# A change to a kernel

A Trainium2 kernel in raw Bass. Each change is traced through the code before it is run; then its result is given, and at the end why.

## The inputs

From the reference program:

~~~python
kernel_name = 'mk_gps_d1_gnn_r8_930cc9'
~~~

The reference program's inputs, by name, type and shape:

~~~text
x: float32 [1250, 512]
src: int32 [41250]
dst: int32 [41250]
edge_weight: float32 [41250]
L0_gnn_W: float32 [512, 512]
L0_gnn_alpha: float32 []
L0_mix_W_qkv: float32 [512, 1536]
L0_mix_random_matrix: float32 [64, 32]
L0_mix_W_out: float32 [512, 512]
L0_mix_b_out: float32 [512]
L0_ffn_gate_w: float32 [8, 512]
L0_ffn_gate_b: float32 [8]
L0_ffn_w1: float32 [8, 512, 2048]
L0_ffn_b1: float32 [8, 2048]
L0_ffn_w2: float32 [8, 2048, 512]
L0_ffn_b2: float32 [8, 512]
~~~

## The kernel

This version passes the check below. Parts that the changes do not touch are left out, as marked.

~~~python
from contextlib import ExitStack
import concourse.bass as bass
from concourse import mybir
ALU = mybir.AluOpType
ACT = mybir.ActivationFunctionType
AX_X = mybir.AxisListType.X
F32 = mybir.dt.float32
F32R = mybir.dt.float32r
BF16 = mybir.dt.bfloat16
I32 = mybir.dt.int32
U32 = mybir.dt.uint32
P = 128
class Chain:
    def __init__(self, eng, sem):
        self.eng, self.sem, self.n = eng, sem, 0
    def __call__(self, ins):
        ins.then_inc(self.sem, 1)
        self.n += 1
        self.eng.wait_ge(self.sem, self.n)
class Region:
    def __init__(self, nc, start):
        self.nc, self.at = nc, -(-start // 32) * 32
    def __call__(self, name, shape, dt=F32):
        t = self.nc.alloc_sbuf_tensor_at(name, shape, dt, offset=self.at)
        size = mybir.dt.size(dt)
        for n in shape[1:]:
            size *= n
        self.at += -(-size // 32) * 32
        assert self.at <= self.nc.sbuf_usable_end, (name, self.at, self.nc.sbuf_usable_end)
        return t
def ds(start, size):
    return bass.ds(start, size)
def gps_layer(nc, x, src, dst, edge_weight, gnn_W, gnn_alpha, W_qkv, R_feat, W_out, b_out,
              gate_w, gate_b, w1, b1, w2, b2, out):
    N, D = x.shape
    E = src.shape[0]
    HD, FD = R_feat.shape
    NH = D // HD
    NE, _, HID = w1.shape
    TOPK = 2
    CAP = int(1.2 * N / NE)
    EPS = 1e-5
    TP = 125
    T = N // TP
    KD = D // P
    NF = NH * FD
    assert T * TP == N and TOPK == 2
    GC, WIN = 5, 26
    GE = GC * P
    FULL = E // GE
    TAIL = E - FULL * GE
    KEYS = T * WIN
    RING = 2
    PSR = 3
    GPI = 6
    TURNS = -(-E // (GE * GPI))
    G = TURNS * GPI
    assert GPI % RING == 0 and GPI % PSR == 0 and TURNS == T + 1 and 0 < TAIL and FULL < G
    NWIN = -(-N // WIN)
    AW = max(NWIN * WIN, N + WIN)
    SLOTS = 188
    SB = 96
    BLOCKS = (slice(0, SB), slice(SB, SLOTS))
    ROWS = 2 * SB
    TRASH = NE * ROWS
    HT = HID // P
    CH = 4
    NCH = HT // CH
    NP = 2 * NCH
    WR = 4
    LEAD = WR - 1
    assert SLOTS >= CAP and CH == KD and WR == NCH
    xg_rows = nc.dram_tensor("xg_rows", (TRASH + TOPK * N, D), F32, kind="Internal").ap()
    y_rows = nc.dram_tensor("y_rows", (NE * ROWS, D), F32, kind="Internal").ap()
    ctx = ExitStack()
    with ctx:
        def sem(name):
            return ctx.enter_context(nc.semaphore(name))
        bank = [ctx.enter_context(nc.psum_tensor(f"bank{i}", [P, 512], F32)) for i in range(8)]
        keep = Region(nc, nc.sbuf_base)
        X = keep("X", [TP, T + 1, D])
        ident = keep("ident", [P, P])
        ones_f = keep("ones_f", [P, 1])
        ones_b = keep("ones_b", [TP, TP], BF16)
# ... lines 85 to 99 left out
        gath_idx = keep("gath_idx", [TP, TOPK * T], U32)
        comb_w = keep("comb_w", [TP, TOPK * T])
        graph = Region(nc, keep.at)
        A = graph("A", [TP, T, AW])
# ... lines 104 to 117 left out
        KV = graph("KV", [P, 2, 260])
        shared = graph.at
        H_hi = graph("H_hi", [TP, T, D], F32R)
        QT = graph("QT", [P, 2, N])
        Wo_hi = Region(nc, graph.at)("Wo_hi", [P, KD, D], F32R)
        xnT = graph("xnT", [P, KD, TP])
        V = graph("V", [TP, D])
# ... lines 125 to 181 left out
        moe = Region(nc, keep.at)
# ... lines 183 to 186 left out
        flat = [TP, T * NE]
        mx = moe("mx", [TP, T])
        ex = moe("ex", shp)
        sm = moe("sm", [TP, 2, T])
        pr = moe("pr", shp)
        cmp_gt = moe("cmp_gt", [TP, T * NE, NE])
        cmp_eq = moe("cmp_eq", [TP, T * NE, NE])
        lower_e = moe("lower_e", [TP, NE, NE])
        rank = moe("rank", flat)
        is_k = moe("is_k", [TP, TOPK, T * NE])
        routed = moe("routed", flat)
        wm = moe("wm", flat)
        bits = moe("bits", [TP, 3, NE], I32)
        thr = moe("thr", [TP, NE], I32)
        next_bits = moe("next_bits", [TP, 3, NE], I32)
        cand = moe("cand", [TP, 3, NE], I32)
        next_cand = moe("next_cand", [TP, 3, NE], I32)
        over = moe("over", [TP, 3, T * NE], BF16)
        n_over = moe("n_over", [TP, 3, NE])
        grown = moe("grown", [TP, 3, NE])
        more = moe("more", [TP, NE], I32)
        above = moe("above", flat, BF16)
        tied = moe("tied", flat, BF16)
        room = moe("room", [TP, 2, NE])
        fits = moe("fits", [TP, 2, T * NE])
        sel = moe("sel", flat, BF16)
        first_row = moe("first_row", flat)
        slot = moe("slot", [TP, 2, T * NE])
        p_sel = moe("p_sel", flat)
        trash = moe("trash", [TP, TOPK * T])
        pick = moe("pick", [TP, 3, TOPK, T * NE])
        sel_k = moe("sel_k", [TP, 2, TOPK * T])
        slot_k = moe("slot_k", [TP, TOPK * T])
# ... lines 220 to 223 left out
        em = Region(nc, over_)
        xg = em("xg", [SB, 2, D])
        xgT = em("xgT", [P, KD, 2 * SLOTS], F32R)
        yT = em("yT", [P, KD, SLOTS])
        y_cross = em("y_cross", [P, KD, SLOTS])
        y = em("y", [SB, 2, D])
        hid = em("hid", [P, HT, 2 * SLOTS], F32R)
        pre = em("pre", [P, 4, SLOTS])
        gel = em("gel", [P, 4, SLOTS])
        cm = Region(nc, keep.at)
        got = cm("got", [TP, 4, TOPK, D])
        part = cm("part", [TP, 4, D])
        res = cm("res", [TP, 4, D])
        rows_zeroed = sem("rows_zeroed"); edges_in = sem("edges_in"); x_in = sem("x_in")
        qk_in = sem("qk_in"); r_in = sem("r_in"); g_in = sem("g_in"); v_in = sem("v_in")
        small_in = sem("small_in"); wo_in = sem("wo_in"); bo_in = sem("bo_in")
        ident_made = sem("ident_made"); consts_made = sem("consts_made"); A_step = sem("A_step")
        xg_zeroed = sem("xg_zeroed")
# ... lines 242 to 257 left out
        x2_ready = sem("x2_ready")
        std2_done = sem("std2_done"); rstd2_ready = sem("rstd2_ready"); xn2_ready = sem("xn2_ready"); xn2_kept = sem("xn2_kept")
        xn2T_out = sem("xn2T_out"); xn2T_ready = sem("xn2T_ready"); gate_out = sem("gate_out"); lg_ready = sem("lg_ready")
        route_consts = sem("route_consts"); route_step = sem("route_step"); exp_ready = sem("exp_ready")
        over_ready = sem("over_ready"); over_out = sem("over_out"); srch_step = sem("srch_step")
        mask_ready = sem("mask_ready"); rank_out = sem("rank_out"); idx_ready = sem("idx_ready")
        scattered = sem("scattered")
        raw_in = [sem(f"raw_in{i}") for i in range(WR)]
        w_hi_ready = sem("w_hi_ready"); w_lo_ready = sem("w_lo_ready"); w_end_hi = sem("w_end_hi"); w_end_ready = sem("w_end_ready"); piece_out = sem("piece_out")
        xg_in = sem("xg_in"); xgT_out = sem("xgT_out"); x_hi_ready = sem("x_hi_ready"); x_lo_ready = sem("x_lo_ready")
        hid_out = sem("hid_out"); pre_ready = sem("pre_ready"); hid_hi_ready = sem("hid_hi_ready")
        hid_lo_ready = sem("hid_lo_ready"); gelu_done = sem("gelu_done"); y_cross_ready = sem("y_cross_ready"); yT_ready = sem("yT_ready")
        y_out = sem("y_out"); y_ready = sem("y_ready"); y_stored = sem("y_stored")
        got_in = [sem(f"got_in{i}") for i in range(4)]
        part_ready = sem("part_ready"); res_ready = sem("res_ready")
        stored = [sem(f"stored{i}") for i in range(4)]
        EDGE_STEPS, EXP_AT, GEN_STEPS, SRCH, ROUNDS, ROUNDS_TURN = 8, 2, 8, 8, 15, 5
        S_QKT, S_EDGE = 0, 2 * KD
        S_MAP = S_EDGE + 7
        S_GT = S_MAP + 4
        S_SMALL = S_GT + KD
        N_SETUP = S_SMALL + 1
        block = ctx.enter_context(nc.Block())
        def bc(ap, shape):
            return ap.to_broadcast(shape)
        def row3(t):
            return t[:, :].rearrange("g (c p) -> g c p", c=GC)
        @block.sync
        def _(sp):
            sp.wait_ge(rows_zeroed, 1)
            for row, vec in ((row_src, src), (row_dst, dst), (row_w, edge_weight)):
                sp.dma_start(row[0:FULL, :], vec[0:FULL * GE].rearrange("(g e) -> g e", e=GE)).then_inc(edges_in, 16)
                sp.dma_start(row[FULL:FULL + 1, 0:TAIL], vec[FULL * GE:E].rearrange("(a e) -> a e", a=1)).then_inc(edges_in, 16)
            sp.dma_start(raw_qk[:], W_qkv[:, 0:2 * D].rearrange("(k p) n -> p k n", p=P)).then_inc(qk_in, 16)
            sp.wait_ge(consts_made, 1)
            for j in range(2):
                sp.dma_start(Rbd[j * HD:(j + 1) * HD, j * FD:(j + 1) * FD], R_feat).then_inc(r_in, 16)
            for p in (slice(0, 112), slice(112, TP)):
                sp.dma_start(X[p, 0:T, :], x.rearrange("(t p) d -> p t d", p=TP)[p]).then_inc(x_in, 16)
            sp.dma_start(raw_g[:], gnn_W.rearrange("(k p) n -> p k n", p=P)).then_inc(g_in, 16)
            sp.dma_start(Wcat[:, :, D:2 * D], W_qkv[:, 2 * D:3 * D].rearrange("(k p) n -> p k n", p=P)).then_inc(v_in, 16)
            sp.dma_start(Wo[:], W_out.rearrange("(k p) n -> p k n", p=P)).then_inc(wo_in, 16)
            sp.dma_start(bo_all[:], b_out.partition_broadcast(TP)).then_inc(bo_in, 16)
            sp.dma_start(xg_rows[0:TRASH, :].rearrange("(b p) d -> p b d", p=SB),
                         bc(zero_rows[:, :].unsqueeze(1), [SB, TRASH // SB, D])).then_inc(xg_zeroed, 16)
            sp.wait_ge(x2_ready, T)
            def load_piece(e, c):
                if c < NCH:
                    part = w1[ds(e, 1), :, c * 512:(c + 1) * 512].rearrange("e (k p) h -> p (e k) h", p=P)
                else:
                    part = w2[ds(e, 1), (c - NCH) * 512:(c - NCH + 1) * 512, :].rearrange("e (j p) d -> p (e j) d", p=P)
                sp.dma_start(raw[:, c % WR], part).then_inc(raw_in[c % WR], 16)
            def load_xg(e):
                sp.dma_start(xg[:], xg_rows[ds(e * ROWS, ROWS), :].rearrange("(c p) d -> p c d", p=SB)).then_inc(xg_in, 16)
            def store_y(e):
                sp.wait_ge(y_ready, 2 * e + 4)
                sp.dma_start(y_rows[ds(e * ROWS, ROWS), :].rearrange("(c p) d -> p c d", p=SB), y[:]).then_inc(y_stored, 16)
            def expert(e, first, last_one):
                if not last_one:
                    sp.wait_ge(xgT_out, e * 2 + 2)
                    load_xg(e + 1)
                for c in range(NP):
                    ahead = c + LEAD + WR
                    if not last_one or ahead < NP:
                        sp.wait_ge(w_lo_ready, e * NP + (c + LEAD + 1))
                        sp.wait_ge(w_end_ready, e * NP + (c + LEAD + 1))
                        load_piece(e + ahead // NP, ahead % NP)
                    if c == 1 and not first:
                        store_y(e - 1)
            for c in range(WR):
                load_piece(0, c)
            sp.wait_ge(scattered, 16 * TOPK * T)
            sp.wait_ge(xg_zeroed, 16)
            load_xg(0)
            for c in range(LEAD):
                sp.wait_ge(w_lo_ready, c + 1)
                sp.wait_ge(w_end_ready, c + 1)
                load_piece(0, WR + c)
            expert(0, True, False)
            with sp.Fori(1, NE - 1) as e:
                expert(e, False, False)
            expert(NE - 1, False, True)
            store_y(NE - 1)
            for t in range(T):
                sp.wait_ge(res_ready, t + 1)
                sp.dma_start(out[t * TP:(t + 1) * TP, :], res[:, t % 4, :]).then_inc(stored[t % 4], 16)
            for i in range(4):
                sp.wait_ge(stored[i], 16 * len(range(i, T, 4)))
        @block.gpsimd
        def _(pool):
# ... lines 348 to 355 left out
            g.memset(Rbd[:], 0.0).then_inc(consts_made, 1)
            pool.wait_ge(consts_made, 1)
            g.affine_select(out=ident[:], in_=ident[:], compare_op=ALU.not_equal, fill=1.0, base=0,
                            pattern=[[-1, P]], channel_multiplier=1).then_inc(ident_made, 1)
# ... lines 360 to 370 left out
            g.memset(tri_b[:], 1.0).then_inc(consts_made, 1)
            pool.wait_ge(consts_made, 3)
            g.affine_select(out=tri_b[:], in_=tri_b[:], compare_op=ALU.is_gt, fill=0.0, base=0,
                            pattern=[[1, TP]], channel_multiplier=-1).then_inc(consts_made, 1)
            g.memset(A[:], 0.0).then_inc(A_step, 1)
            def distances(gi, s):
                g.tensor_tensor(away[:, s], bc(iota_k[:, :].unsqueeze(1), [P, GC, KEYS]),
                                bc(col_key[:, ds(gi, 1), :].rearrange("p a c -> p (a c)").unsqueeze(2), [P, GC, KEYS]),
                                ALU.subtract).then_inc(away_ready, 1)
            pool.wait_ge(act_setup, S_MAP)
            for s in range(RING):
                distances(s, s)
            with pool.Fori(1, G // RING) as n:
                for s in range(RING):
                    pool.wait_ge(key_ready, n * RING + (s + 1 - RING))
                    distances(n * RING + s, s)
            pool.wait_ge(x2_ready, T)
            g.memset(lower_e[:], 1.0).then_inc(route_consts, 1)
            pool.wait_ge(route_consts, 1)
            g.affine_select(out=lower_e[:], in_=lower_e[:], compare_op=ALU.is_gt, fill=0.0, base=0,
                            pattern=[[1, NE], [-1, NE]], channel_multiplier=0).then_inc(route_consts, 1)
            g.iota(first_row[:], [[0, T], [ROWS, NE]], base=0, channel_multiplier=0, allow_small_or_imprecise_dtypes=True)
            g.iota(trash[:], [[N, TOPK], [TP, T]], base=TRASH, channel_multiplier=1,
                   allow_small_or_imprecise_dtypes=True).then_inc(route_consts, 1)
            pool.wait_ge(idx_ready, 1)
            pool.wait_ge(xn2_kept, T)
            pool.wait_ge(xg_zeroed, 16)
            for t in range(T):
                for k in range(TOPK):
                    g.indirect_dma_start(out=xg_rows, out_offset=bass.IndirectOffsetOnAxis(ap=scat_idx[:, k * T + t:k * T + t + 1], axis=0),
                                         in_=xn2[:, t, :], in_offset=None).then_inc(scattered, 16)
            with pool.Fori(0, NE * NP // WR) as n:
                for c in range(WR):
                    pool.wait_ge(w_hi_ready, (n * WR + c) * (CH - 1) + 1)
                    g.tensor_tensor(parts[:, c, 0, CH - 1, :], raw[:, c, CH - 1, :], bc(zero_c[:, 0:1], [P, 512]), ALU.add).then_inc(w_end_hi, 1)
                    pool.wait_ge(w_hi_ready, (n * WR + c) * (CH - 1) + (CH - 1))
                    g.tensor_tensor(parts[:, c, 1, CH - 2, :], raw[:, c, CH - 2, :], parts[:, c, 0, CH - 2, :].bitcast(F32), ALU.subtract)
                    pool.wait_ge(w_end_hi, n * WR + (c + 1))
                    g.tensor_tensor(parts[:, c, 1, CH - 1, :], raw[:, c, CH - 1, :], parts[:, c, 0, CH - 1, :].bitcast(F32),
                                    ALU.subtract).then_inc(w_end_ready, 1)
            pool.wait_ge(y_stored, 16 * (NE + 1))
            for t in range(T):
                if t >= 4:
                    pool.wait_ge(res_ready, t - 3)
                for k in range(TOPK):
                    g.indirect_dma_start(out=got[:, t % 4, k, :], out_offset=None, in_=y_rows,
                                         in_offset=bass.IndirectOffsetOnAxis(ap=gath_idx[:, k * T + t:k * T + t + 1], axis=0)
                                         ).then_inc(got_in[t % 4], 16)
        @block.tensor
        def _(pe):
            mm, tr = nc.tensor.matmul, nc.tensor.transpose
            def begin(k):
                if k >= 8:
                    pe.wait_ge(act_setup, k - 7)
                return bank[k % 8]
# ... lines 426 to 428 left out
            for s in range(2 * KD):
# ... lines 430 to 432 left out
                last.then_inc(pe_setup, 1)
            pe.wait_ge(edge_step, EDGE_STEPS)
            for k, row in enumerate((r_f, key_f, w_hi, w_lo, blk_f, dst_f)):
                ps = begin(S_EDGE + k)
# ... lines 437 to 441 left out
            tr(ps[0:1, 0:G], dst_f[:, 0:1], ident[0:G, 0:G])
            mm(ps[0:1, 128:129], n_in[:], ones_f[0:G, :], start=True, stop=True).then_inc(pe_setup, 1)
            pe.wait_ge(r_in, 32)
            for s in range(4):
# ... lines 446 to 468 left out
            PT, PA, PB, PKV, PKS = bank[3], bank[4], bank[5], bank[6], bank[7]
            def products(ps, slot):
                for j in range(GC):
                    for part in range(2):
                        last = mm(ps[:, 0:KEYS], src_w[:, slot, j, part * P:(part + 1) * P], key1h[:, slot, j, :],
                                  start=(j == 0 and part == 0), stop=(j == GC - 1 and part == 1))
                return last
            def group(gi, s):
                pe.wait_ge(src_ready, gi + 1)
                pe.wait_ge(key_ready, gi + 1)
                products(bank[s % PSR], s % RING).then_inc(grp_out, 1)
            def tile_work(i, first):
                G_ = lambda s: group(i * GPI + s, s)
# ... lines 482 to 487 left out
                def project(ps, cols, ks):
                    for k in ks:
                        last = mm(ps, xnT[:, k, :], Wcat[:, k, cols], start=(k == 0), stop=(k == KD - 1))
                    return last
# ... lines 492 to 524 left out
            with pe.If(some):
                pe.nop().then_inc(gen_out, 1)
                with pe.Fori(0, NWIN * G) as n:
                    pe.wait_ge(gen_step, n * GEN_STEPS + 7)
                    products(bank[0], 0).then_inc(gen_out, 1)
            PZ, PN, PG, PM, PX, PL = bank[4], bank[5], bank[0], bank[1], bank[2], bank[7]
            SPLIT = ((0, 0), (0, 1), (1, 0))
            def gate(t):
                for k in range(KD):
                    last = mm(PL[0:TP, 0:NE], xn2T[:, k, :], gwT[:, k, :], start=(k == 0), stop=(k == KD - 1))
                last.then_inc(gate_out, 1)
            def turn_xn2(t):
                pe.wait_ge(xn2_ready, t + 1)
                for k in range(KD):
                    last = tr(PX[:, k * TP:(k + 1) * TP], xn2_t[:, k * P:(k + 1) * P], ident[0:TP, 0:TP])
                last.then_inc(xn2T_out, 1)
# ... lines 541 to 578 left out
            turn_xn2(T - 1)
            pe.wait_ge(xn2T_ready, T)
            gate(T - 1)
            pe.wait_ge(consts_made, 4)
            with pe.Fori(0, ROUNDS) as n:
                pe.wait_ge(over_ready, n + 1)
                mm(bank[0][0:TP, 0:3 * T * NE], ones_b[:], over[:, :, :].rearrange("p j f -> p (j f)"),
                   start=True, stop=True).then_inc(over_out, 1)
            def ranks(ps, mask):
                mm(ps[0:TP, 0:T * NE], tri_b[:], mask[:], start=True, stop=False, skip_group_check=True)
                for s in range(1, T):
                    last = mm(ps[0:TP, s * NE:T * NE], ones_b[:], mask[:, 0:(T - s) * NE], start=False,
                              stop=(s == T - 1), skip_group_check=True)
                last.then_inc(rank_out, 1)
            pe.wait_ge(mask_ready, 2)
            mm(bank[1][0:TP, 0:T * NE], ones_b[:], above[:], start=True, stop=True).then_inc(rank_out, 1)
            ranks(bank[2], tied)
            pe.wait_ge(mask_ready, 3)
            ranks(bank[3], sel)
            PH, PX, PO = (bank[0], bank[1], bank[4]), (bank[2], bank[3]), (*bank[5:8], bank[4])
            WIDE = max(SLOTS, 256)
            def turn_in(e):
                pe.wait_ge(xg_in, (e + 1) * 16)
                for h in range(2):
                    for k in range(2):
                        for c in range(2):
                            n = BLOCKS[c].stop - BLOCKS[c].start
                            o = k * SLOTS + c * SB
                            last = tr(PX[h][:, o:o + n], xg[0:n, c, (2 * h + k) * P:(2 * h + k + 1) * P], ident[0:n, 0:n])
                    last.then_inc(xgT_out, 1)
            def turn_out(e):
                pe.wait_ge(yT_ready, e + 1)
                for c in range(2):
                    for d in range(KD):
                        last = tr(PX[c][0:BLOCKS[c].stop - BLOCKS[c].start, d * P:(d + 1) * P], yT[:, d, BLOCKS[c]], ident[:])
                    last.then_inc(y_out, 1)
            def split_product(ps, slot, row, col, moving, start, stop):
                cols = slice(col * P, (col + 1) * P)
                mm(ps[:, 0:2 * SLOTS], parts[:, slot, 0, row, cols], moving, start=start, stop=False, skip_group_check=True)
                return mm(ps[:, 0:WIDE], parts[:, slot, 1, row, cols], moving[:, 0:WIDE], start=False, stop=stop,
                          skip_group_check=True)
            def expert(e, first, last_one):
                for c in range(NP):
                    pe.wait_ge(w_lo_ready, e * NP + (c + 1))
                    pe.wait_ge(w_end_ready, e * NP + (c + 1))
                    if c == 0:
                        pe.wait_ge(x_hi_ready, e * 2 + 2)
                        pe.wait_ge(x_lo_ready, e * 2 + 2)
                    if c == NP - 1 and not last_one:
                        pe.wait_ge(y_ready, e * 2 + 2)
                        turn_in(e + 1)
                    for j in range(CH):
                        if c < NCH:
                            q = CH * c + j
                            pe.wait_ge(pre_ready, e * HT + (q + 1))
                            if q == 2 and not first:
                                pe.wait_ge(yT_ready, e)
                            for k in range(KD):
                                last = split_product(PH[q % 3], c % WR, k, j, xgT[:, k, :], k == 0, k == KD - 1)
                            last.then_inc(hid_out, 1)
                        else:
                            q = CH * (c - NCH) + j
                            if q % 2 == 0:
                                pe.wait_ge(hid_lo_ready, e * (HT // 2) + (q // 2 + 1))
                            for d in range(KD):
                                if q == 0 and d == KD - 1:
                                    pe.wait_ge(pre_ready, e * HT + (HT + 2))
                                last = split_product(PO[d], c % WR, j, d, hid[:, q, :], q == 0, q == HT - 1)
                    if c >= NCH:
                        last.then_inc(piece_out, 1)
                    if c == 0 and not first:
                        turn_out(e - 1)
# ... lines 651 to 657 left out
        def _(act):
# ... lines 659 to 664 left out
            def take(k):
                act.wait_ge(pe_setup, k + 1)
                return bank[k % 8]
            def square(gi, s):
                act.wait_ge(away_ready, gi + 1)
                av(away[:, s % RING], away[:, s % RING], ACT.Square).then_inc(square_ready, 1)
            def one_hot(gi, s, free=None):
                act.wait_ge(square_ready, gi + 1)
                if free is not None:
                    act.wait_ge(grp_out, free)
                av(key1h[:, s % RING], away[:, s % RING], ACT.Relu, bias=1.0, scale=-1.0).then_inc(key_ready, 1)
# ... lines 676 to 704 left out
            PT, PA, PB, PKV, PKS = bank[3], bank[4], bank[5], bank[6], bank[7]
            def ahead(i, s, last_turn=False):
                gi = i * GPI
                if not last_turn or s + 1 < GPI:
                    one_hot(gi + (s + 1), s + 1, gi + (s + 1))
                if not last_turn or s + 2 < GPI:
                    square(gi + (s + 2), s + 2)
# ... lines 712 to 737 left out
            PG, PX = bank[0], bank[2]
# ... lines 739 to 742 left out
            def at_hi(t, half):
                tiles = slice(half * T // 2, (half + 1) * T // 2)
                av(At[:, 0, tiles, :], A[:, tiles, ds(t * TP, TP)], ACT.Copy).then_inc(at_hi_ready, 1)
            def std2(t):
                act.wait_ge(x2_ready, t + 1)
                av(sd2[:], stats[:, 1, 1:2], ACT.Sqrt, bias=eps_c[:]).then_inc(std2_done, 1)
            def take_xn2(t):
                act.wait_ge(xn2_ready, t + 1)
                av(xn2[:, ds(t, 1), :].rearrange("p a d -> p (a d)"), xn2_t[:], ACT.Copy).then_inc(xn2_kept, 1)
                act.wait_ge(xn2T_out, t + 1)
                av(xn2T[:], PX[:, 0:KD * TP].rearrange("p (k t) -> p k t", k=KD), ACT.Copy).then_inc(xn2T_ready, 1)
# ... lines 754 to 783 left out
            PH, PX, PO = (bank[0], bank[1], bank[4]), (bank[2], bank[3]), (*bank[5:8], bank[4])
            def split_hi(e, c, j):
                if j == CH - 1:
                    return
                if j == 0:
                    act.wait_ge(raw_in[c % WR], (e * (NP // WR) + (c // WR + 1)) * 16)
                    if c < NCH:
                        act.wait_ge(piece_out, e * NCH + (c + 1))
                    else:
                        act.wait_ge(hid_out, e * HT + CH * (c - NCH + 1))
                av(parts[:, c % WR, 0, j, :], raw[:, c % WR, j, :], ACT.Copy).then_inc(w_hi_ready, 1)
            def x_hi(e):
                for h in range(2):
                    act.wait_ge(xgT_out, e * 2 + (h + 1))
                    av(xgT[:, 2 * h:2 * h + 2, 0:SLOTS], PX[h][:, 0:2 * SLOTS].rearrange("p (k c) -> p k c", k=2), ACT.Copy).then_inc(x_hi_ready, 1)
            def cross_y(e):
                act.wait_ge(piece_out, e * NCH + 2 * NCH)
                for d in range(KD):
                    av(y_cross[:, d, :], PO[d][:, SLOTS:2 * SLOTS], ACT.Identity, bias=b2T[:, ds(e * KD + d, 1)]).then_inc(y_cross_ready, 1)
            def take_y(e):
                act.wait_ge(y_out, e * 2 + 1)
                act.wait_ge(y_stored, (e + 1) * 16)
                av(y[:, 0, :], PX[0][0:SB, :], ACT.Copy).then_inc(y_ready, 1)
            def expert(e, first, last_one):
                if not first:
                    cross_y(e - 1)
                for c in range(NP):
                    for j in range(CH):
                        q = CH * c + j
                        if not last_one or c + LEAD < NP:
                            split_hi(e + (c + LEAD) // NP, (c + LEAD) % NP, j)
                        if c < NCH and j % 2 == 1:
                            two = slice(q % 4 - 1, q % 4 + 1)
                            for b in (q - 1, q):
                                act.wait_ge(pre_ready, e * HT + (b + 4))
                                gelu = av(gel[:, b % 4, :], pre[:, b % 4, :], ACT.Gelu, bias=b1T[:, ds(e * HT + b, 1)])
                            gelu.then_inc(gelu_done, 1)
                            act.wait_ge(gelu_done, e * (HT // 2) + (q // 2 + 1))
                            av(hid[:, q - 1:q + 1, 0:SLOTS], gel[:, two, :], ACT.Copy).then_inc(hid_hi_ready, 1)
                    if c == 1 and not first:
                        take_y(e - 1)
                    if c == NP - 1 and not last_one:
                        x_hi(e + 1)
# ... lines 827 to 841 left out
        def _(dve):
# ... lines 843 to 873 left out
            PT, PA, PB = bank[3], bank[4], bank[5]
            def wait_apart(sem, value):
                dve.wait_ge(sem, value)
                dve.sem_inc(waited_apart, 1)
            def sources(gi, slot):
                for j in range(GC):
                    last = v.scalar_tensor_tensor(
                        out=src_w[:, slot, j, :].rearrange("p (a k) -> p a k", a=2),
                        in0=bc(iota_r[:, :].unsqueeze(1), [P, 2, P]),
                        scalar=col_r[:, ds(gi, 1), j],
                        in1=bc(col_w[:, ds(gi, 1), j, :].rearrange("p a w -> p (a w)").unsqueeze(2), [P, 2, P]),
                        op0=ALU.is_equal, op1=ALU.mult)
                return last
            def add_group(gi, s):
                at = dve.value_load(first_dst[0:1, ds(gi, 1)], min_val=0, max_val=N - 1)
                dve.wait_ge(grp_out, gi + 2)
                dve.wait_ge(A_step, gi + 1)
                win = A[:, :, ds(at, WIN)]
                v.tensor_tensor(win, win, bank[s % PSR][0:TP, 0:KEYS].rearrange("p (b w) -> p b w", b=T), ALU.add).then_inc(A_step, 1)
            dve.wait_ge(act_setup, S_MAP)
            dve.wait_ge(edge_step, EDGE_STEPS)
            def norm_tile(i):
                v.tensor_scalar(xn[:], X[:, ds(i, 1), :].rearrange("p a d -> p (a d)"), mv[:, ds(i, 1), 0], rstd[:, ds(i, 1)],
                                ALU.subtract, ALU.mult).then_inc(xn_ready, 1)
# ... lines 898 to 942 left out
                        def link(ins):
                            k[0] += 1
                            ins.then_inc(gen_step, 1)
                            dve.wait_ge(gen_step, n * GEN_STEPS + k[0])
# ... lines 947 to 963 left out
            PZ, PN, PM, PL = bank[4], bank[5], bank[1], bank[7]
# ... lines 965 to 967 left out
            def at_lo(t, half):
                dve.wait_ge(at_hi_ready, t * 2 + (half + 1))
                tiles = slice(half * T // 2, (half + 1) * T // 2)
                v.tensor_tensor(At[:, 1, tiles, :], A[:, tiles, ds(t * TP, TP)], At[:, 0, tiles, :].bitcast(F32),
                                ALU.subtract).then_inc(at_lo_ready, 1)
            def norm2(t):
                dve.wait_ge(std2_done, t + 1)
                v.reciprocal(rstd2[:], sd2[:]).then_inc(rstd2_ready, 1)
                dve.wait_ge(rstd2_ready, t + 1)
                v.tensor_scalar(xn2_t[:], X[:, ds(t, 1), :].rearrange("p a d -> p (a d)"), stats[:, 1, 0:1], rstd2[:],
                                ALU.subtract, ALU.mult).then_inc(xn2_ready, 1)
            def logits(t):
                dve.wait_ge(gate_out, t + 1)
                v.tensor_tensor(lg[:, ds(t, 1), :].rearrange("p a e -> p (a e)"), PL[0:TP, 0:NE], gate_b_all[:], ALU.add).then_inc(lg_ready, 1)
            def mix_tile(t, first, last_one):
# ... lines 983 to 1002 left out
                dve.wait_ge(x2_step, t * 5 + 1)
                v.scalar_tensor_tensor(out=xt, in0=agg_neg[:], scalar=alpha_neg[:, 0:1], in1=xt, op0=ALU.mult, op1=ALU.add).then_inc(x2_step, 1)
                dve.wait_ge(x2_step, t * 5 + 2)
                v.tensor_tensor(xt, xt, agg_pos[:], ALU.add).then_inc(x2_step, 1)
# ... lines 1007 to 1021 left out
            st = Chain(dve, route_step)
            def tv(ap):
                return ap.rearrange("p (t e) -> p t e", e=NE)
            dve.wait_ge(lg_ready, T)
# ... lines 1026 to 1054 left out
            with dve.Fori(0, ROUNDS // ROUNDS_TURN) as n:
                for r in range(ROUNDS_TURN):
                    k = [0]
                    def link(ins, wait=True):
                        k[0] += 1
                        ins.then_inc(srch_step, 1)
                        if wait:
                            dve.wait_ge(srch_step, n * (SRCH * ROUNDS_TURN) + (SRCH * r + k[0]))
                    v.tensor_tensor(over[:, :, :].rearrange("p j (t e) -> p j t e", e=NE), bc(tv(wm[:, :]).unsqueeze(1), [TP, 3, T, NE]),
                                    bc(cand[:, :, :].bitcast(F32).unsqueeze(2), [TP, 3, T, NE]), ALU.is_ge).then_inc(over_ready, 1)
                    link(v.tensor_tensor(thr[:], thr[:], more[:], ALU.bitwise_or), wait=False)
                    link(v.tensor_scalar(bits[:], bits[:], 2, None, ALU.logical_shift_right))
                    link(v.tensor_scalar(next_bits[:], bits[:], 2, None, ALU.logical_shift_right))
                    link(v.tensor_tensor(next_cand[:], next_bits[:], bc(thr[:, :].unsqueeze(1), [TP, 3, NE]), ALU.bitwise_or), wait=False)
                    dve.wait_ge(over_out, n * ROUNDS_TURN + (r + 1))
                    link(v.tensor_reduce(n_over[:], bank[0][0:TP, 0:3 * T * NE].rearrange("p (j t e) -> p j e t", j=3, t=T), AX_X, ALU.add))
                    link(v.scalar_tensor_tensor(out=grown[:], in0=n_over[:], scalar=CAP - 0.5, in1=bc(bits[:, 0:1, :], [TP, 3, NE]),
                                                op0=ALU.is_ge, op1=ALU.mult))
                    with nc.allow_low_precision(reason="up to three times a power of two: exact as an integer"):
                        link(v.tensor_reduce(more[:], grown[:, :, :].rearrange("p j e -> p e j"), AX_X, ALU.add))
                    link(v.tensor_tensor(cand[:], next_cand[:], bc(more[:, :].unsqueeze(1), [TP, 3, NE]), ALU.bitwise_or))
            st(v.tensor_tensor(thr[:], thr[:], more[:], ALU.bitwise_or))
            thr_b = bc(thr[:, :].bitcast(F32).unsqueeze(1), shp)
            v.tensor_tensor(tv(above[:, :]), tv(wm[:, :]), thr_b, ALU.is_gt).then_inc(mask_ready, 1)
            v.tensor_tensor(tv(tied[:, :]), tv(wm[:, :]), thr_b, ALU.is_equal).then_inc(mask_ready, 1)
            dve.wait_ge(rank_out, 1)
            st(v.tensor_reduce(room[:, 0, :], bank[1][0:TP, 0:T * NE].rearrange("p (t e) -> p e t", t=T), AX_X, ALU.add))
            st(v.tensor_scalar(room[:, 1, :], room[:, 0, :], -1.0, float(CAP), ALU.mult, ALU.add))
            dve.wait_ge(rank_out, 2)
            st(v.tensor_tensor(tv(fits[:, 0, :]), tv(bank[2][0:TP, 0:T * NE]), bc(room[:, 1, :].unsqueeze(1), shp), ALU.is_lt))
            st(v.tensor_tensor(fits[:, 1, :], fits[:, 0, :], tied[:], ALU.mult))
            v.tensor_tensor(sel[:], fits[:, 1, :], above[:], ALU.add).then_inc(mask_ready, 1)
            dve.wait_ge(mask_ready, 3)
            v.tensor_tensor(p_sel[:], prf, sel[:], ALU.mult)
            dve.wait_ge(rank_out, 3)
            st(v.tensor_tensor(slot[:, 0, :], bank[3][0:TP, 0:T * NE], first_row[:], ALU.add))
            st(v.tensor_tensor(slot[:, 1, :], slot[:, 0, :], sel[:], ALU.mult))
            kf = [TP, TOPK, T * NE]
            v.tensor_tensor(pick[:, 0], is_k[:], bc(slot[:, 1:2, :], kf), ALU.mult)
            v.tensor_tensor(pick[:, 1], is_k[:], bc(sel[:, :].unsqueeze(1), kf), ALU.mult)
            st(v.tensor_tensor(pick[:, 2], is_k[:], bc(p_sel[:, :].unsqueeze(1), kf), ALU.mult))
            pk = lambda i: pick[:, i].rearrange("p k (t e) -> p (k t) e", e=NE)
            v.tensor_reduce(slot_k[:], pk(0), AX_X, ALU.add)
            v.tensor_reduce(comb_w[:], pk(2), AX_X, ALU.add)
            st(v.tensor_reduce(sel_k[:, 0, :], pk(1), AX_X, ALU.add))
            v.tensor_copy(gath_idx[:], slot_k[:])
            st(v.tensor_scalar(sel_k[:, 1, :], sel_k[:, 0, :], -1.0, 1.0, ALU.mult, ALU.add))
            st(v.tensor_tensor(scat_f[:, 0, :], sel_k[:, 1, :], trash[:], ALU.mult))
            st(v.tensor_tensor(scat_f[:, 1, :], scat_f[:, 0, :], slot_k[:], ALU.add))
            v.tensor_copy(scat_idx[:], scat_f[:, 1, :]).then_inc(idx_ready, 1)
            PH, PX, PO = (bank[0], bank[1], bank[4]), (bank[2], bank[3]), (*bank[5:8], bank[4])
            def split_lo(e, c, j):
                if j < CH - 2:
                    dve.wait_ge(w_hi_ready, (e * NP + c) * (CH - 1) + (j + 1))
                    low = v.tensor_tensor(parts[:, c % WR, 1, j, :], raw[:, c % WR, j, :], parts[:, c % WR, 0, j, :].bitcast(F32), ALU.subtract)
                    if j == CH - 3:
                        low.then_inc(w_lo_ready, 1)
            def x_lo(e):
                for h in range(2):
                    dve.wait_ge(x_hi_ready, e * 2 + (h + 1))
                    k = slice(2 * h, 2 * h + 2)
                    v.tensor_tensor(xgT[:, k, SLOTS:], PX[h][:, 0:2 * SLOTS].rearrange("p (k c) -> p k c", k=2),
                                    xgT[:, k, 0:SLOTS].bitcast(F32), ALU.subtract).then_inc(x_lo_ready, 1)
            def hid_lo(e, q):
                dve.wait_ge(hid_hi_ready, e * (HT // 2) + (q // 2 + 1))
                v.tensor_tensor(hid[:, q:q + 2, SLOTS:], gel[:, q % 4:q % 4 + 2, :], hid[:, q:q + 2, 0:SLOTS].bitcast(F32),
                                ALU.subtract).then_inc(hid_lo_ready, 1)
            def add_y(e):
                dve.wait_ge(piece_out, e * NCH + 2 * NCH)
                for d in range(KD):
                    dve.wait_ge(y_cross_ready, e * KD + (d + 1))
                    last = v.tensor_tensor(yT[:, d, :], PO[d][:, 0:SLOTS], y_cross[:, d, :], ALU.add)
                last.then_inc(yT_ready, 1)
            def take_y(e):
                dve.wait_ge(y_out, e * 2 + 2)
                dve.wait_ge(y_stored, (e + 1) * 16)
                v.tensor_copy(y[0:SLOTS - SB, 1, :], PX[1][0:SLOTS - SB, :]).then_inc(y_ready, 1)
            def expert(e, first, last_one):
                if not first:
                    add_y(e - 1)
                for c in range(NP):
                    for j in range(CH):
                        q = CH * c + j
                        if c < NCH:
                            dve.wait_ge(hid_out, e * HT + (q + 1))
                            v.tensor_reduce(pre[:, q % 4, :], PH[q % 3][:, 0:2 * SLOTS].rearrange("p (a s) -> p s a", a=2),
                                            AX_X, ALU.add).then_inc(pre_ready, 1)
                        if c < NCH and j == 3:
                            hid_lo(e, q - 3)
                        if 0 < c <= NCH and j == 0:
                            hid_lo(e, q - 2)
                        if j > 0 and (not last_one or c + LEAD < NP):
                            split_lo(e + (c + LEAD) // NP, (c + LEAD) % NP, j - 1)
                    if c == 1 and not first:
                        take_y(e - 1)
                    if c == NP - 1 and not last_one:
                        x_lo(e + 1)
            for c in range(LEAD):
                for j in range(CH):
                    split_lo(0, c, j)
            x_lo(0)
            v.memset(y[:], 0.0)
            expert(0, True, False)
            with dve.Fori(1, NE - 1) as e:
                expert(e, False, False)
            expert(NE - 1, False, True)
            add_y(NE - 1)
            take_y(NE - 1)
            for t in range(T):
                dve.wait_ge(got_in[t % 4], 32 * (t // 4 + 1))
                if t >= 4:
                    dve.wait_ge(stored[t % 4], 16 * (t // 4))
                v.scalar_tensor_tensor(out=part[:, t % 4, :], in0=got[:, t % 4, 0, :], scalar=comb_w[:, t:t + 1], in1=X[:, t, :],
                                       op0=ALU.mult, op1=ALU.add).then_inc(part_ready, 1)
                dve.wait_ge(part_ready, t + 1)
                v.scalar_tensor_tensor(out=res[:, t % 4, :], in0=got[:, t % 4, 1, :], scalar=comb_w[:, T + t:T + t + 1],
                                       in1=part[:, t % 4, :], op0=ALU.mult, op1=ALU.add).then_inc(res_ready, 1)
_INS = ['x', 'src', 'dst', 'edge_weight', 'L0_gnn_W', 'L0_gnn_alpha', 'L0_mix_W_qkv', 'L0_mix_random_matrix',
        'L0_mix_W_out', 'L0_mix_b_out', 'L0_ffn_gate_w', 'L0_ffn_gate_b', 'L0_ffn_w1', 'L0_ffn_b1', 'L0_ffn_w2',
        'L0_ffn_b2']
_OUTS = [((1250, 512), 'float32')]
def kernel(**inputs):
    import numpy as _np
# ... lines 1178 to 1182 left out
    for name in _INS:
# ... lines 1184 to 1187 left out
        args.append(nc.dram_tensor(f"in_{name}_dram", a.shape, _mybir.dt.from_np(a.dtype), kind="ExternalInput").ap())
    for i, (shape, dtype) in enumerate(_OUTS):
        dt = _mybir.dt.from_np(_np.dtype(dtype))
        args.append(nc.dram_tensor(f"out_{i}_dram", shape, dt, kind="ExternalOutput").ap())
    gps_layer(nc, *args)
    r = _run(nc, [arrays], core_ids=[0])
    got = tuple(r.results[0][f"out_{i}_dram"] for i in range(len(_OUTS)))
    return got[0]
~~~

## The check

Each version is built for the chip and then run in the instruction-level simulator with its race detector on. The run must end, and the outputs must be finite and agree with the reference within bounds. A version can fail by a data race, a semaphore race, a deadlock, NaN or inf, wrong values, a read of memory that it has not written, or a refusal by the build. The simulator fills memory that was never written with NaN and refuses most reads of bytes that still belong to an earlier tile.

## Change 1, to the kernel above

~~~diff
--- before.py
+++ after.py
@@ -193,6 +193,7 @@
         cmp_eq = moe("cmp_eq", [TP, T * NE, NE])
         lower_e = moe("lower_e", [TP, NE, NE])
         rank = moe("rank", flat)
+        earlier = moe("earlier", flat)
         is_k = moe("is_k", [TP, TOPK, T * NE])
         routed = moe("routed", flat)
         wm = moe("wm", flat)
@@ -202,7 +203,6 @@
         cand = moe("cand", [TP, 3, NE], I32)
         next_cand = moe("next_cand", [TP, 3, NE], I32)
         over = moe("over", [TP, 3, T * NE], BF16)
-        n_over = moe("n_over", [TP, 3, NE])
         grown = moe("grown", [TP, 3, NE])
         more = moe("more", [TP, NE], I32)
         above = moe("above", flat, BF16)
@@ -230,9 +230,9 @@
         hid = em("hid", [P, HT, 2 * SLOTS], F32R)
         pre = em("pre", [P, 4, SLOTS])
         gel = em("gel", [P, 4, SLOTS])
+        got_low = em("got_low", [TP, T, D])
         cm = Region(nc, keep.at)
-        got = cm("got", [TP, 4, TOPK, D])
-        part = cm("part", [TP, 4, D])
+        got = cm("got", [TP, 4, D])
         res = cm("res", [TP, 4, D])
         rows_zeroed = sem("rows_zeroed"); edges_in = sem("edges_in"); x_in = sem("x_in")
         qk_in = sem("qk_in"); r_in = sem("r_in"); g_in = sem("g_in"); v_in = sem("v_in")
@@ -261,17 +261,18 @@
         route_consts = sem("route_consts"); route_step = sem("route_step"); exp_ready = sem("exp_ready")
         over_ready = sem("over_ready"); over_out = sem("over_out"); srch_step = sem("srch_step")
         mask_ready = sem("mask_ready"); rank_out = sem("rank_out"); idx_ready = sem("idx_ready")
-        scattered = sem("scattered")
+        gath_ready = sem("gath_ready"); scattered = sem("scattered")
         raw_in = [sem(f"raw_in{i}") for i in range(WR)]
         w_hi_ready = sem("w_hi_ready"); w_lo_ready = sem("w_lo_ready"); w_end_hi = sem("w_end_hi"); w_end_ready = sem("w_end_ready"); piece_out = sem("piece_out")
         xg_in = sem("xg_in"); xgT_out = sem("xgT_out"); x_hi_ready = sem("x_hi_ready"); x_lo_ready = sem("x_lo_ready")
         hid_out = sem("hid_out"); pre_ready = sem("pre_ready"); hid_hi_ready = sem("hid_hi_ready")
         hid_lo_ready = sem("hid_lo_ready"); gelu_done = sem("gelu_done"); y_cross_ready = sem("y_cross_ready"); yT_ready = sem("yT_ready")
         y_out = sem("y_out"); y_ready = sem("y_ready"); y_stored = sem("y_stored")
+        got_low_in = sem("got_low_in")
         got_in = [sem(f"got_in{i}") for i in range(4)]
         part_ready = sem("part_ready"); res_ready = sem("res_ready")
         stored = [sem(f"stored{i}") for i in range(4)]
-        EDGE_STEPS, EXP_AT, GEN_STEPS, SRCH, ROUNDS, ROUNDS_TURN = 8, 2, 8, 8, 15, 5
+        EDGE_STEPS, EXP_AT, GEN_STEPS, SRCH, ROUNDS, ROUNDS_TURN = 8, 2, 8, 7, 15, 5
         S_QKT, S_EDGE = 0, 2 * KD
         S_MAP = S_EDGE + 7
         S_GT = S_MAP + 4
@@ -328,6 +329,7 @@
                 load_piece(0, c)
             sp.wait_ge(scattered, 16 * TOPK * T)
             sp.wait_ge(xg_zeroed, 16)
+            sp.wait_ge(gath_ready, 1)
             load_xg(0)
             for c in range(LEAD):
                 sp.wait_ge(w_lo_ready, c + 1)
@@ -408,14 +410,18 @@
                     pool.wait_ge(w_end_hi, n * WR + (c + 1))
                     g.tensor_tensor(parts[:, c, 1, CH - 1, :], raw[:, c, CH - 1, :], parts[:, c, 0, CH - 1, :].bitcast(F32),
                                     ALU.subtract).then_inc(w_end_ready, 1)
+            pool.wait_ge(gath_ready, 1)
+            def gather(to, k, t, rows):
+                return g.indirect_dma_start(out=to, out_offset=None, in_=rows,
+                                            in_offset=bass.IndirectOffsetOnAxis(ap=gath_idx[:, k * T + t:k * T + t + 1], axis=0))
+            pool.wait_ge(y_stored, 16 * NE)
+            for t in range(T):
+                gather(got_low[:, t, :], 0, t, y_rows[0:(NE - 1) * ROWS, :]).then_inc(got_low_in, 16)
             pool.wait_ge(y_stored, 16 * (NE + 1))
             for t in range(T):
                 if t >= 4:
                     pool.wait_ge(res_ready, t - 3)
-                for k in range(TOPK):
-                    g.indirect_dma_start(out=got[:, t % 4, k, :], out_offset=None, in_=y_rows,
-                                         in_offset=bass.IndirectOffsetOnAxis(ap=gath_idx[:, k * T + t:k * T + t + 1], axis=0)
-                                         ).then_inc(got_in[t % 4], 16)
+                gather(got[:, t % 4, :], 1, t, y_rows).then_inc(got_in[t % 4], 16)
         @block.tensor
         def _(pe):
             mm, tr = nc.tensor.matmul, nc.tensor.transpose
@@ -582,8 +588,9 @@
             pe.wait_ge(consts_made, 4)
             with pe.Fori(0, ROUNDS) as n:
                 pe.wait_ge(over_ready, n + 1)
-                mm(bank[0][0:TP, 0:3 * T * NE], ones_b[:], over[:, :, :].rearrange("p j f -> p (j f)"),
-                   start=True, stop=True).then_inc(over_out, 1)
+                for t in range(T):
+                    last = mm(bank[0][0:TP, 0:3 * NE], ones_b[:], over[:, :, t * NE:(t + 1) * NE], start=(t == 0), stop=(t == T - 1))
+                last.then_inc(over_out, 1)
             def ranks(ps, mask):
                 mm(ps[0:TP, 0:T * NE], tri_b[:], mask[:], start=True, stop=False, skip_group_check=True)
                 for s in range(1, T):
@@ -1067,8 +1074,7 @@
                     link(v.tensor_scalar(next_bits[:], bits[:], 2, None, ALU.logical_shift_right))
                     link(v.tensor_tensor(next_cand[:], next_bits[:], bc(thr[:, :].unsqueeze(1), [TP, 3, NE]), ALU.bitwise_or), wait=False)
                     dve.wait_ge(over_out, n * ROUNDS_TURN + (r + 1))
-                    link(v.tensor_reduce(n_over[:], bank[0][0:TP, 0:3 * T * NE].rearrange("p (j t e) -> p j e t", j=3, t=T), AX_X, ALU.add))
-                    link(v.scalar_tensor_tensor(out=grown[:], in0=n_over[:], scalar=CAP - 0.5, in1=bc(bits[:, 0:1, :], [TP, 3, NE]),
+                    link(v.scalar_tensor_tensor(out=grown[:], in0=bank[0][0:TP, 0:3 * NE].rearrange("p (j e) -> p j e", j=3), scalar=CAP - 0.5, in1=bc(bits[:, 0:1, :], [TP, 3, NE]),
                                                 op0=ALU.is_ge, op1=ALU.mult))
                     with nc.allow_low_precision(reason="up to three times a power of two: exact as an integer"):
                         link(v.tensor_reduce(more[:], grown[:, :, :].rearrange("p j e -> p e j"), AX_X, ALU.add))
@@ -1085,19 +1091,15 @@
             st(v.tensor_tensor(fits[:, 1, :], fits[:, 0, :], tied[:], ALU.mult))
             v.tensor_tensor(sel[:], fits[:, 1, :], above[:], ALU.add).then_inc(mask_ready, 1)
             dve.wait_ge(mask_ready, 3)
-            v.tensor_tensor(p_sel[:], prf, sel[:], ALU.mult)
             dve.wait_ge(rank_out, 3)
             st(v.tensor_tensor(slot[:, 0, :], bank[3][0:TP, 0:T * NE], first_row[:], ALU.add))
             st(v.tensor_tensor(slot[:, 1, :], slot[:, 0, :], sel[:], ALU.mult))
             kf = [TP, TOPK, T * NE]
             v.tensor_tensor(pick[:, 0], is_k[:], bc(slot[:, 1:2, :], kf), ALU.mult)
-            v.tensor_tensor(pick[:, 1], is_k[:], bc(sel[:, :].unsqueeze(1), kf), ALU.mult)
-            st(v.tensor_tensor(pick[:, 2], is_k[:], bc(p_sel[:, :].unsqueeze(1), kf), ALU.mult))
+            st(v.tensor_tensor(pick[:, 1], is_k[:], bc(sel[:, :].unsqueeze(1), kf), ALU.mult))
             pk = lambda i: pick[:, i].rearrange("p k (t e) -> p (k t) e", e=NE)
             v.tensor_reduce(slot_k[:], pk(0), AX_X, ALU.add)
-            v.tensor_reduce(comb_w[:], pk(2), AX_X, ALU.add)
             st(v.tensor_reduce(sel_k[:, 0, :], pk(1), AX_X, ALU.add))
-            v.tensor_copy(gath_idx[:], slot_k[:])
             st(v.tensor_scalar(sel_k[:, 1, :], sel_k[:, 0, :], -1.0, 1.0, ALU.mult, ALU.add))
             st(v.tensor_tensor(scat_f[:, 0, :], sel_k[:, 1, :], trash[:], ALU.mult))
             st(v.tensor_tensor(scat_f[:, 1, :], scat_f[:, 0, :], slot_k[:], ALU.add))
@@ -1152,6 +1154,19 @@
             for c in range(LEAD):
                 for j in range(CH):
                     split_lo(0, c, j)
+            v.tensor_tensor(p_sel[:], prf, sel[:], ALU.mult)
+            st(v.tensor_tensor(c4(cmp_gt), bc(tv(routed[:, :]).unsqueeze(2), [TP, T, NE, NE]),
+                               bc(lower_e[:, :, :].unsqueeze(1), [TP, T, NE, NE]), ALU.mult))
+            st(v.tensor_reduce(earlier[:], cmp_gt[:], AX_X, ALU.add))
+            for k in range(TOPK):
+                last = v.scalar_tensor_tensor(out=is_k[:, k, :], in0=earlier[:], scalar=float(k), in1=routed[:],
+                                              op0=ALU.is_equal, op1=ALU.mult)
+            st(last)
+            v.tensor_tensor(pick[:, 0], is_k[:], bc(slot[:, 1:2, :], kf), ALU.mult)
+            st(v.tensor_tensor(pick[:, 2], is_k[:], bc(p_sel[:, :].unsqueeze(1), kf), ALU.mult))
+            v.tensor_reduce(comb_w[:], pk(2), AX_X, ALU.add)
+            st(v.tensor_reduce(slot_k[:], pk(0), AX_X, ALU.add))
+            v.tensor_copy(gath_idx[:], slot_k[:]).then_inc(gath_ready, 1)
             x_lo(0)
             v.memset(y[:], 0.0)
             expert(0, True, False)
@@ -1160,15 +1175,17 @@
             expert(NE - 1, False, True)
             add_y(NE - 1)
             take_y(NE - 1)
+            dve.wait_ge(got_low_in, 16 * T)
             for t in range(T):
-                dve.wait_ge(got_in[t % 4], 32 * (t // 4 + 1))
+                v.scalar_tensor_tensor(out=X[:, t, :], in0=got_low[:, t, :], scalar=comb_w[:, t:t + 1], in1=X[:, t, :],
+                                       op0=ALU.mult, op1=ALU.add).then_inc(part_ready, 1)
+            for t in range(T):
+                dve.wait_ge(got_in[t % 4], 16 * (t // 4 + 1))
+                dve.wait_ge(part_ready, t + 1)
                 if t >= 4:
                     dve.wait_ge(stored[t % 4], 16 * (t // 4))
-                v.scalar_tensor_tensor(out=part[:, t % 4, :], in0=got[:, t % 4, 0, :], scalar=comb_w[:, t:t + 1], in1=X[:, t, :],
-                                       op0=ALU.mult, op1=ALU.add).then_inc(part_ready, 1)
-                dve.wait_ge(part_ready, t + 1)
-                v.scalar_tensor_tensor(out=res[:, t % 4, :], in0=got[:, t % 4, 1, :], scalar=comb_w[:, T + t:T + t + 1],
-                                       in1=part[:, t % 4, :], op0=ALU.mult, op1=ALU.add).then_inc(res_ready, 1)
+                v.scalar_tensor_tensor(out=res[:, t % 4, :], in0=got[:, t % 4, :], scalar=comb_w[:, T + t:T + t + 1],
+                                       in1=X[:, t, :], op0=ALU.mult, op1=ALU.add).then_inc(res_ready, 1)
 _INS = ['x', 'src', 'dst', 'edge_weight', 'L0_gnn_W', 'L0_gnn_alpha', 'L0_mix_W_qkv', 'L0_mix_random_matrix',
         'L0_mix_W_out', 'L0_mix_b_out', 'L0_ffn_gate_w', 'L0_ffn_gate_b', 'L0_ffn_w1', 'L0_ffn_b1', 'L0_ffn_w2',
         'L0_ffn_b2']
~~~

### Trace

1. Hunks in order.
 - `earlier` is added to `moe` and `n_over` removed.
 - `got_low` [TP, T, D] is appended to `em`. In `cm`, `got` shrinks to [TP, 4, D] and `part` goes.
 - New semaphores are `gath_ready` and `got_low_in`; `SRCH` goes from 8 to 7.
 - SP waits on `gath_ready` before `load_xg(0)`.
 - Pool waits on `gath_ready`, gathers k=0 rows into `got_low` after `y_stored` 16*NE, and gathers k=1 rows into `got` after 16*(NE+1).
 - PE: the count becomes T accumulating matmuls into `bank[0][0:TP, 0:3*NE]`.
 - DVE search: the `n_over` reduce goes and `grown` reads PSUM.
 - DVE routing: `p_sel`, `pick[:, 2]`, `comb_w` and `gath_idx` move to after `split_lo(0, ...)`, with `is_k` recomputed by expert index.
 - DVE end: X is updated in place from `got_low`, then `res` is formed from `got` and X.

2. Sizes: D=512, T=10, TP=125, KD=CH=WR=NCH=4, HT=16, NP=8. SLOTS=188 fits CAP=187, with NE=8 and ROWS=192.

3. Search counts. The `link` calls left are thr, bits, next_bits, next_cand, grown, more, cand: seven. Round r of turn n waits at `n * 35 + 7r + k`, so turn 0 ends at 35 and turn 1 starts at 36. `SRCH`=7 agrees.

4. Count matmul. `ones_b` is [125,125] bf16. The moving operand `over[:, :, t*8:(t+1)*8]` has 3x8 = 24 columns, stepped by 80 elements between j. The output has 24 fp32 columns in one bank. With `start=(t == 0)` and `stop=(t == T - 1)` the first matmul clears the bits, and nine add. The column order is j then e, matching `"p (j e) -> p j e"`. The sum over partitions and t is the old total.
 Does the 3-D moving operand against a 2-D output pass the builder? Element counts agree and every later dim is a free step; the Trainium skill does not say that shapes must match. A small build risk stays.

5. Ordering of bank 0. Round n's `last.then_inc(over_out, 1)` follows nine earlier matmuls; the Trainium skill's TensorE page says matmuls complete in program order, so `over_out` n+1 covers all ten. May round n+1's `start` hit `grown`'s read? PE needs `over_ready` n+2, from an op placed after the `link` waits on `grown`, `more` and `cand`. Ordered. The rewrite of `over` follows `over_out`. `grown` has one PSUM input and one SBUF input, which is legal on VectorE.

6. What does k=0 now mean? `lower_e` keeps 1 where e - e' > 0. `cmp_gt[t, e, e'] = routed[t, e'] * lower_e[e, e']`, and its sum over e' is the number of routed experts below e. With two routed experts, `earlier`==0 selects the lower index and 1 the higher. The lower is at most expert 6, so its row is below 7*192 = 1344 = `(NE - 1) * ROWS`. A dropped token has slot 0 and weight 0, hence row 0, which is written. So the limited source holds every index.
 The scatter still uses the old `is_k`; each (token, expert) slot is the same whichever k carries it, so scatter and gather agree.

7. DVE data dependences of the moved block. `p_sel` has no wait of its own, but the next `st` waits on a later instruction of the strict FIFO before anything reads it. `cmp_gt` to `earlier`, `earlier` to `is_k`, `is_k` to `pick`, and `pick` to `comb_w`/`slot_k` each cross an `st`. `comb_w` reads `pick[:, 2]`, which the `st` closes; `gath_idx` reads `slot_k` after its `st`. `slot_k`'s old readers were closed by the `scat_f` chain. `c4` and `prf` come from left-out lines; `prf` was already used here, `c4` is not seen defined.

8. Is the scratch alive that late? The first `em` write is `xg` by SP, which now has `sp.wait_ge(gath_ready, 1)`. That semaphore comes from the block's last instruction. `xgT` by ACT follows `xgT_out`, hence `xg_in`, hence `gath_ready`. `hid`, `pre`, `gel` come later, and DVE's own `x_lo` and `memset(y)` follow in program order, with `x_lo`'s wait between. Allocation lines for `raw` and `parts` and the value of `over_` are left out, so overlap of `parts` with scratch cannot be tested; `raw` is loaded while routing runs, so it is apart from scratch already.

9. Deadlock? DVE's `split_lo(0, c, j)` for c=0..2 needs `w_hi_ready` from ACT on pieces 0..2, which SP loads before its new wait. Scatters need only `idx_ready`, `xn2_kept` and `xg_zeroed`. So `gath_ready` is reached without `load_xg(0)`. Pool's wait comes after its Fori and is then already met.

10. `y_stored`. `take_y(e)` waits 16*(e+1), so one 16 comes from a left-out place before expert 0; 16*NE then means stores 0..6. Can store 7 fill the count early? It needs `y_ready`, raised only by `take_y(7)` after `y_stored` 128. No. The low gather reads rows below 1344, store 7 writes 1344 and up: disjoint.

11. `got_low` place. It sits 50304 bytes into `em`, 20480 long, past `gel`, so expert 7's live `em` tiles are apart. `cm` now ends 16384 past `keep.at`, below it if `over_` is at or after `keep.at`. The total space depends on left-out lines and cannot be formed; `Region`'s assert would refuse an overflow.

12. The end loops. `got_low_in` is awaited at 160, the full sum of ten DMAs, so no partial count matters. Each X update reads and writes the same elements. In the second loop t=0 needs `got_in[0]` 16 and `part_ready` 1; t=4 needs 32 and `stored[0]` 16; t=9 needs `got_in[1]` 48 and `part_ready` 10. Gather 4 waits `res_ready` 1, so `got[:, 0]` has been read; one DMA is in flight per semaphore. Index columns t and T+t match k=0 and k=1.

13. Weighing. No fault follows from the printed lines. The riskiest new access is the gather from `y_rows` while expert 7 is still to be stored, closed by the 1344-row limit together with `earlier`'s index order. The scratch kept longer is closed by `sp.wait_ge(gath_ready, 1)`. The remaining doubt is a build refusal over space or the matmul's operand form. Forecast: a pass.

Verdict before the run: it passes the check (chance of passing: 84 in 100).

### Result

The version passed the check.

## Why change 1 passed

A near version failed with a data race:

~~~text
RaceCondition: Single-core race (core 0)
WRITE(xg_174) without proper synchronization with prior op READ(pr_143) which is DVE instruction #813, but this WRITE is only synchronized with DVE instructions through #806. The current op is SDMA packets on HWDGE queue of SP (qSPDynamicHW) engines 0,1,2,3,4,5,6,7,8,9,10,11,12,13,14,15 (#20 on engine 0).
Prior Instruction I-4444 : DVE TensorTensor out=[dt.float32@p_sel_167_set:[[80, 125], [1, 80]]] in=[dt.float32@pr_143_set:[[80, 125], [1, 80]], dt.bfloat16@sel_164_set:[[80, 125], [1, 80]]] op=AluOpType.mult 
[cut]
~~~

From that version to this one:

~~~diff
--- before.py
+++ after.py
@@ -330,4 +330,5 @@
             sp.wait_ge(scattered, 16 * TOPK * T)
             sp.wait_ge(xg_zeroed, 16)
+            sp.wait_ge(gath_ready, 1)
             load_xg(0)
             for c in range(LEAD):
@@ -411,15 +412,15 @@
                                     ALU.subtract).then_inc(w_end_ready, 1)
             pool.wait_ge(gath_ready, 1)
-            def gather(to, k, t):
-                return g.indirect_dma_start(out=to, out_offset=None, in_=y_rows,
+            def gather(to, k, t, rows):
+                return g.indirect_dma_start(out=to, out_offset=None, in_=rows,
                                             in_offset=bass.IndirectOffsetOnAxis(ap=gath_idx[:, k * T + t:k * T + t + 1], axis=0))
             pool.wait_ge(y_stored, 16 * NE)
             for t in range(T):
-                gather(got_low[:, t, :], 0, t).then_inc(got_low_in, 16)
+                gather(got_low[:, t, :], 0, t, y_rows[0:(NE - 1) * ROWS, :]).then_inc(got_low_in, 16)
             pool.wait_ge(y_stored, 16 * (NE + 1))
             for t in range(T):
                 if t >= 4:
                     pool.wait_ge(res_ready, t - 3)
-                gather(got[:, t % 4, :], 1, t).then_inc(got_in[t % 4], 16)
+                gather(got[:, t % 4, :], 1, t, y_rows).then_inc(got_in[t % 4], 16)
         @block.tensor
         def _(pe):
~~~

The easiest break was scratch lifetime. The moved block now runs after `split_lo(0, c, j)`, later than `idx_ready`, yet still reads routing tiles such as `pr` (likely through `prf`) and `sel`. `load_xg(0)` writes `xg`, and the message shows that this write conflicts with `pr`.

The old waits reach only as far as the scatters. Pool issues those after `idx_ready`, which `v.tensor_copy(scat_idx[:], ...)` raises before the moved block.

The near version lacked `sp.wait_ge(gath_ready, 1)` before `load_xg(0)`. Its message says the write to `xg` was synchronized with DVE only through #806, while the read of `pr` is #813, the `p_sel` multiply. Six `split_lo` subtractions (three pieces, two each) stand between, so #806 is likely the `scat_idx` copy.

In the passing version, `gath_ready` is raised by `v.tensor_copy(gath_idx[:], slot_k[:])`, the last instruction of the block. The preceding `st` waits cover the reads of `pr`, `routed`, `is_k` and `pick`. Instructions with no `st` of their own, such as the `p_sel` multiply and `comb_w`'s reduce, are covered by the next `st`, which waits on a later instruction of DVE's strict FIFO (a skill page's rule).

The rule comes from the message: a DMA overwriting reused bytes must be synchronized with every compute instruction that read them before. The wait cannot hang, because pieces 0 to 2 are requested before it and the block needs no `xg`.

On a chip. No chip run of this version is shown, and a pass in the simulator leaves that open.

The trace in hindsight. The forecast was right. Step 8 decided it: it named the scratch kept alive and closed it with the `gath_ready` wait.

One clause of step 10 is false: "raised only by `take_y(7)`". Every `take_y` raises `y_ready`. Store 7 waits for 2 * 7 + 4 = 18, and only the last two of those increments come from `take_y(7)`, so the conclusion stands.

Steps 7, 8, 10 and 11 rested in part on left-out lines: `c4` and `prf`, `parts` and `over_`, the first `y_stored` 16, and the space total.

The pass settles for the simulator the 3-D moving operand of step 4, the unseen overlap of step 8 and the space of step 11. Step 13's 1344-row limit is read from code; no run shown isolates it.

To carry over. When work is moved past the semaphore that used to mark a scratch area as free, check that the first DMA into the reused bytes waits on the last instruction of the moved work.
